# A change to a kernel

A Trainium2 kernel in raw Bass. Each change is traced through the code before it is run; then its result is given, and at the end why.

## The inputs

The reference program's inputs, by name, type and shape:

~~~text
L0_attn_x: float32 [8, 256, 128]
L0_attn_Wz: float32 [128, 128]
L0_attn_bz: float32 [128]
L0_attn_Wh: float32 [128, 128]
L0_attn_bh: float32 [128]
L0_ffn_Wqkv: float32 [6, 128, 3072]
L0_ffn_q_scale: float32 [6, 64]
L0_ffn_k_scale: float32 [6, 64]
L0_ffn_Wo: float32 [6, 1024, 128]
L0_ffn_ln_g: float32 [6, 128]
L0_ffn_ln_b: float32 [6, 128]
L0_ffn_W1: float32 [6, 128, 682]
L0_ffn_b1: float32 [6, 682]
L0_ffn_W2: float32 [6, 341, 128]
L0_ffn_b2: float32 [6, 128]
L1_attn_Wqa: float32 [128, 64]
L1_attn_Wqb: float32 [64, 128]
L1_attn_Wkva: float32 [128, 32]
L1_attn_Wkvb: float32 [32, 64]
L1_attn_Wout: float32 [128, 128]
L1_attn_bout: float32 [128]
L1_ffn_W1: float32 [8, 128, 512]
L1_ffn_b1: float32 [8, 512]
L1_ffn_W2: float32 [8, 512, 128]
L1_ffn_b2: float32 [8, 128]
L1_ffn_Wg: float32 [128, 8]
L1_ffn_bg: float32 [8]
~~~

## The kernel

This version passes the check below. Parts that the changes do not touch are left out, as marked.

~~~python
import math
from contextlib import ExitStack
import numpy as np
import concourse.bass as bass
from concourse import mybir
from concourse.bass import ds
F32 = mybir.dt.float32
BF16 = mybir.dt.bfloat16
I32 = mybir.dt.int32
U32 = mybir.dt.uint32
ALU = mybir.AluOpType
ACT = mybir.ActivationFunctionType
AX = mybir.AxisListType
P = 128
D = 128
NB, SEQ = 8, 256
NT = SEQ // P
DEPTH = 6
# ... lines 19 to 32 left out
NE, DFF = 8, 512
EC = DFF // P
TILES = NB * NT
NSLOT = 2
ROWN = D + 4
# ... lines 38 to 61 left out
class Signal:
    def __init__(self, sem, per=1, credit=0):
        self.sem, self.per, self.credit = sem, per, credit
    def after(self, n, k=None):
        return (n + self.credit) * self.per + (self.per if k is None else k) if self.per > 1 else n + self.credit + 1
    def start(self, eng):
        if self.credit:
            eng.sem_inc(self.sem, self.credit * self.per)
def steps(eng, count, lag):
    for s in range(lag):
        yield s, (lambda d, s=s: s >= d)
# ... lines 73 to 75 left out
        yield s, (lambda d, s=s: s - d < count)
def mixed_kernel(nc, A, out):
    with ExitStack() as ctx:
        def sb(name, shape, dt=F32):
            return ctx.enter_context(nc.sbuf_tensor(name, shape, dt))
        def sig(name, per=1, credit=0):
            return Signal(ctx.enter_context(nc.semaphore(name)), per, credit)
        bank = [ctx.enter_context(nc.psum_tensor(f"bank{i}", [P, 512], F32)) for i in range(8)]
        const = sb("const", [P, CONST_N])
        def cst(name):
            a, b = CONST_COLS[name]
            return const[:, a:b] if b <= CONST_N else late_const[:, a - CONST_N:b - CONST_N]
        ident = cst("ident")
# ... lines 89 to 93 left out
        xT = sb("xT", [P, NB * SEQ])
        uT = sb("uT", [P, NB * SEQ])
        lns = sb("lns", [P, SEQ])
# ... lines 97 to 135 left out
        w2 = sb("w2", [P, FC, D])
        lngb = sb("lngb", [P, 2])
        b1c = sb("b1c", [P, 2, FC])
        b2c = sb("b2c", [P, 1])
        gs = sb("gs", [P, FC, SEQ])
# ... lines 141 to 147 stand in the diff
        conesb = sb("conesb", [P, GRP, 32])
        cnb = sb("cnb", [P, KVH, GRP])
        late = kBD[:, :, :, :, :].rearrange("p h q e k -> p (h q e k)")
        ckm = late[:, 0:2048].rearrange("p (j k) -> p j k", j=2 * GRP)
        ct = late[:, 2048:3072].rearrange("p (m k) -> p m k", m=2)
        cq = late[:, 3072:3584]
# ... lines 154 to 156 left out
        late = attT[:, :, :].rearrange("p c k -> p (c k)")
        con, crd = late[:, 0:SEQ], late[:, SEQ:2 * SEQ]
# ... lines 159 to 166 left out
        dix, dixf = sb("dix", [P, NT, 8], U32), sb("dixf", [P, NSLOT, NT])
        ddiff, dexp, dden = sb("ddiff", [P, NT]), sb("dexp", [P, NT]), sb("dden", [P, NT])
        dwT = xn1[0:NE, :]
        late_const = kr[:, :, :, :].rearrange("p u h d -> p (u h d)")[:, 0:LATE_N]
        wA = sb("wA", [P, NB * NT, NE])
        acc = sb("acc", [P, NB * SEQ])
        late = vBD[:, :, :, :, :, :].rearrange("p h w e q d -> p (h w e q d)")
        we = late.rearrange("p (e m f) -> p e m f", e=NE, m=2)
        b1e = sb("b1e", [P, NE, EC])
        late = kBD[:, :, :, :, :].rearrange("p h q e k -> p (h q e k)")
# ... lines 177 to 182 left out
        late = ob[:, :, :, :].rearrange("p m h d -> p (m h d)")
        b1buf = [late[:, EC * k:EC * (k + 1)] for k in range(3)]
        ybase = late[:, 16:16 + NBUF]
        yidx = ybase.bitcast(U32)
# ... lines 187 to 193 stand in the diff
        count = late[:, 224:224 + NE]
        xg = [x[:, :, :, :].rearrange("p m h d -> p (m h d)")[:, 0:NSLOT * NT * ROWN].rearrange("p (m t c) -> p m t c", m=NSLOT, t=NT)
              for x in (t1, t2)]
        xnG = uT[:, 0:SEQ]
        gst, gmv, gve, gy = wst[:, 0:NT, :], wmv[:, 0:NT, :], wve[:, 0:NT], wy[:, 0:NT]
        late = pr[:, :, :, :].rearrange("p m h d -> p (m h d)")
        over = late[:, 256:256 + NE * TILES].rearrange("p (e k) -> p e k", e=NE)
        ntile = late[:, 384:384 + NE]
# ... lines 202 to 218 left out
        ln_in = sig("ln_in", credit=1)
        ln_t1 = sig("ln_t1", credit=1)
        ln_tok = sig("ln_tok", credit=1)
        ln_stats = sig("ln_stats", credit=1)
# ... lines 223 to 253 left out
        add_u = sig("add_u")
        cswap = sig("cswap")
        lat_mm, lat_ev, c_pq, c_pk, c_pv = (sig(x, credit=2) for x in ("lat_mm", "lat_ev", "c_pq", "c_pk", "c_pv"))
        c_mq, c_mk, c_cq, c_ck, cv_ev, c_cv = (sig(x, credit=2) for x in ("c_mq", "c_mk", "c_cq", "c_ck", "cv_ev", "c_cv"))
        c_ckm = sig("c_ckm", per=2)
        c_s, c_max, c_exp, c_pt = (sig(x, credit=12) for x in ("c_s", "c_max", "c_exp", "c_pt"))
        c_pta, c_ptd = sig("c_pta", credit=6), sig("c_ptd", credit=6)
        c_vz, c_one = sig("c_vz"), sig("c_one")
# ... lines 262 to 268 stand in the diff
        d_ln, d_ch, d_tab = sig("d_ln", per=LN_STEPS), sig("d_ch", per=GATE_STEPS, credit=1), sig("d_tab")
        g_rs, g_back, g_out = sig("g_rs", per=2), sig("g_back"), sig("g_out")
        xg_set, xg_sent = sig("xg_set", per=2), sig("xg_sent", per=16 * NSLOT * NT)
# ... lines 272 to 290 left out
        LN_C = DEPTH * NB
        def hold(eng):
            eng.sem_inc(held.sem, 1)
# ... lines 294 to 313 left out
        def wide_rsqrt(pool, w):
            pool.wait_ge(w_mv.sem, w_mv.after(w))
            pool.tensor_scalar(wve[:, :], wmv[:, :, 1], EPS, 1.0, ALU.add, ALU.mult).then_inc(w_rs.sem, 1)
# ... lines 317 to 326 left out
        def ln_turn_in(pe, i, src, dst):
            pe.wait_ge(ln_in.sem, ln_in.after(i))
            pe.wait_ge(ln_tok.sem, ln_tok.after(i - 1))
            for t in range(NT):
                mm = pe.transpose(dst[:, t * P:(t + 1) * P], src[:, t * P:(t + 1) * P], ident)
            mm.then_inc(ln_t1.sem, 1)
        def ln_keep(act, i, src, dst):
            act.wait_ge(ln_t1.sem, ln_t1.after(i))
            act.wait_ge(ln_stats.sem, ln_stats.after(i - 1))
            act.activation(dst, src, ACT.Copy).then_inc(ln_tok.sem, 1)
        def ln_turn_out(pe, i, dst):
            pe.wait_ge(ln_stats.sem, ln_stats.after(i))
# ... lines 339 to 342 left out
        def ln_moments(dve, i, src):
            dve.wait_ge(ln_tok.sem, ln_tok.after(i))
# ... lines 345 to 353 left out
        def ln_rsqrt(pool, i):
            pool.wait_ge(ln_mv.sem, ln_mv.after(i))
            pool.wait_ge(ln_stats.sem, ln_stats.after(i - 1))
            hold(pool)
            pool.tensor_scalar(lnve[:, :], lnmv[:, :, 1], EPS, 1.0, ALU.add, ALU.mult).then_inc(ln_ve.sem, 1)
            pool.wait_ge(ln_ve.sem, ln_ve.after(i))
            pool.tensor_tensor(lny[:, :], lnve[:, :], mhalf[:, 0:NT], ALU.pow).then_inc(ln_rs.sem, 1)
        def ln_normalise(dve, i, src):
# ... lines 362 to 366 left out
            ins.then_inc(ln_stats.sem, 1)
        def ln_negate(pool, i):
            pool.wait_ge(ln_rs.sem, ln_rs.after(i))
            hold(pool)
            pool.tensor_scalar(lnve[:, :], lnmv[:, :, 0], -1.0, 0.0, ALU.mult, ALU.add).then_inc(ln_ng.sem, 1)
            pool.wait_ge(ln_ng.sem, ln_ng.after(i, 1))
            pool.tensor_tensor(lnnb[:, :], lnve[:, :], lny[:, :], ALU.mult).then_inc(ln_ng.sem, 1)
        def ln_scale(act, i):
# ... lines 375 to 377 left out
            ins.then_inc(ln_stats.sem, 1)
        def seq_cols(b, n=SEQ, off=0):
            return ds(b * SEQ + off, n) if not isinstance(b, int) else slice(b * SEQ + off, b * SEQ + off + n)
        def shifted_copy(pool, dst, b, part, n):
            h = D // 2
            pool.tensor_copy(dst[:, 1:SEQ], uT[:, seq_cols(b, SEQ - 1)]).then_inc(part.sem, 1)
# ... lines 384 to 447 left out
        def layers_pe(pe):
            pe.matmul(bank[5][:, :], ident, cst("rot"), start=True, stop=True).then_inc(s_set.sem, 1)
# ... lines 450 to 628 left out
        def norms(dve, i):
# ... lines 630 to 632 left out
            def link(ins):
                nonlocal k
                k += 1
                ins.then_inc(nr.sem, 1)
                if k < NR_STEPS:
                    dve.wait_ge(nr.sem, nr.after(i, k))
# ... lines 639 to 646 left out
        def layers_dve(dve):
            for i, j, live, has, unit in units(dve):
# ... lines 649 to 665 left out
                if has(F_P):
                    _, slot, n = unit(F_P)
                    par = slot % 2
# ... lines 669 to 672 left out
                if j == UPB and live(2):
                    m = i - 2
                    for c in range(FC):
                        dve.wait_ge(g_act.sem, g_act.after(m, c + 1))
                        dve.scalar_tensor_tensor(out=hT[0:FSZ[c], c, :], in0=up[c][0:FSZ[c], 0:SEQ],
                                                 scalar=b1c[0:FSZ[c], 0, c:c + 1], in1=gs[0:FSZ[c], c, :],
                                                 op0=ALU.add, op1=ALU.mult).then_inc(h_mul.sem, 1)
# ... lines 680 to 686 left out
                if has(F_P):
                    _, slot, n = unit(F_P)
                    par = slot % 2
                    dve.wait_ge(o_mm.sem, o_mm.after(n))
                    dve.wait_ge(p_inv.sem, p_inv.after(n))
                    dve.tensor_tensor(ob[:, par], bank[7][:, :].rearrange("p (h d) -> p h d", h=HH),
                                      rinv[:, par, :].unsqueeze(2).broadcast_to([P, HH, DH]), ALU.mult).then_inc(o_norm.sem, 1)
                if has(F_Q):
                    _, slot, n = unit(F_Q)
                    dve.wait_ge(sq_half.sem, sq_half.after(n))
                    dve.tensor_reduce(ss[:, slot, :], sqh[:, :, :], AX.X, ALU.add).then_inc(ss_red.sem, 1)
# ... lines 698 to 710 left out
        def turn_tables(pool, i):
            pool.wait_ge(ld_rot.sem, ld_rot.after(i >> 3))
            pool.wait_ge(k_mul.sem, k_mul.after(UPB * i - 1))
            for t in range(NT):
                ins = pool.tensor_tensor(rot[:, t], rot_base[:, t], qks[:, :, :], ALU.mult)
            ins.then_inc(tabs.sem, 1)
        def layers_pool(pool):
# ... lines 718 to 721 left out
            for i, j, live, has, unit in units(pool):
# ... lines 723 to 725 left out
                if j == UPB and live(-1):
                    pool.wait_ge(v_mm.sem, v_mm.after(UPB * i + UPB - 1))
                    pool.wait_ge(f_res.sem, f_res.after(i + 1 - NB))
                    hold(pool)
                    shifted_copy(pool, xs, (i + 1) & 7, xs_part, i + 1).then_inc(xs_in.sem, 1)
                if has(F_T):
                    it, slot, n = unit(F_T)
                    pool.wait_ge(nr.sem, nr.after(it))
                    for r, add, norm, half in ((qr, q_add, q_norm, 0), (kr, k_add, k_norm, 1)):
                        x = r[:, slot].rearrange("p (h d) -> p h d", d=DH) if half == 0 else r[:, slot]
                        pool.wait_ge(add.sem, add.after(n))
                        pool.tensor_tensor(x, x, rn[:, slot, half * HH:(half + 1) * HH].unsqueeze(2).broadcast_to([P, HH, DH]),
                                           ALU.mult).then_inc(norm.sem, 1)
                if j == 1 and live(2):
                    m = i - 2
                    pool.wait_ge(u_res.sem, u_res.after(2 * m + 1))
                    pool.wait_ge(ln_t1.sem, ln_t1.after(m - 1))
                    hold(pool)
                    shifted_copy(pool, lns, m & 7, ln_part, m).then_inc(ln_in.sem, 1)
# ... lines 745 to 767 left out
        def load_rot(sp, layer):
            half = DH // 2
            sp.wait_ge(tabs.sem, tabs.after(layer * NB - 1))
            hold(sp)
            for m, name in ((0, "L0_ffn_q_scale"), (2, "L0_ffn_k_scale")):
                v = load_row(layer, name)
                sp.dma_start(qks[:, m, :], v.broadcast_to([P, DH])).then_inc(ld_rot.sem, 16)
                sp.dma_start(qks[:, m + 1, 0:half], v[:, half:DH].broadcast_to([P, half])).then_inc(ld_rot.sem, 16)
                sp.dma_start(qks[:, m + 1, half:DH], v[:, 0:half].broadcast_to([P, half])).then_inc(ld_rot.sem, 16)
        def load_qkv(sp, layer, h):
            sp.wait_ge(v_mm.sem, v_mm.after((layer * NB - 1) * UPB + 2 * h + 1))
# ... lines 779 to 782 left out
        def load_wo(sp, layer, h):
            sp.wait_ge(y_mm.sem, y_mm.after((layer * NB - 1) * 2 + h))
# ... lines 785 to 787 left out
        def load_up(sp, layer):
            sp.wait_ge(h_mul.sem, h_mul.after(layer * NB - 1))
# ... lines 790 to 799 left out
        def load_down(sp, layer):
            sp.wait_ge(f_res.sem, f_res.after(layer * NB - 1))
# ... lines 802 to 808 left out
        def blank_rows(sp, part):
            n = NROWS // P // BLANKS
            dst = rows.rearrange("(r p) c -> p r c", p=P)[:, part * n:(part + 1) * n, :]
            sp.dma_start(dst, blank.unsqueeze(1).broadcast_to([P, n, ROWN])).then_inc(ld_late.sem, 16)
# ... lines 813 to 848 left out
        def layers_sp(sp):
# ... lines 850 to 853 left out
            with sp.Fori(0, DEPTH - 1) as layer:
                layer_sp(sp, layer, False)
            layer_sp(sp, DEPTH - 1, True)
        def tail_loads(sp):
            def load(dst, src, **how):
                sp.dma_start(dst, src, **how).then_inc(ld_tail.sem, 16)
            load(wqa[:, :], A["L1_attn_Wqa"])
            load(wqb[:, 0, :], A["L1_attn_Wqb"])
# ... lines 862 to 868 stand in the diff
            load(bgb[:, :], A["L1_ffn_bg"].rearrange("(o e) -> o e", o=1).broadcast_to([P, NE]))
        def swap_weights(dve):
            dve.wait_ge(ld_tail.sem, 16 * TAIL_LOADS)
            dve.tensor_copy(wvb[:, :].rearrange("k (r d) -> k r d", r=KVH), wkvn[:, :, :, 1])
            dve.tensor_copy(wkb[:, 0, :].rearrange("k (r j d) -> k r j d", r=KVH, j=GRP),
                            wkvn[:, :, :, 0].unsqueeze(2).broadcast_to([KVL, KVH, GRP, QD])).then_inc(cswap.sem, 1)
# ... lines 875 to 879 left out
        def xcols(t):
            return xT[:, t * P:(t + 1) * P]
# ... lines 882 to 930 left out
        def gru_dve(dve):
# ... lines 932 to 936 left out
            for g in range(NGR):
                dve.wait_ge(x_turned.sem, g + 1)
                dve.tensor_copy(xT[:, g * GW:(g + 1) * GW], bank[g][:, :]).then_inc(x_kept.sem, 1)
            dve.wait_ge(x_kept.sem, NGR)
            dve.wait_ge(ld_gru.sem, 16 * 4)
            def scan(g):
# ... lines 943 to 945 left out
                dve.tensor_scalar(za, zs, -1.0, 1.0, ALU.mult, ALU.add).then_inc(gru_a.sem, 1)
                dve.scalar_tensor_tensor(out=zb, in0=bank[2 * (g % 2) + 1][:, :], scalar=bzh[:, 1:2], in1=zs,
                                         op0=ALU.add, op1=ALU.mult).then_inc(gru_b.sem, 1)
# ... lines 949 to 970 left out
            wide_normalise(dve, 1, xtok, wnorm)
        QUADS = ((0, 0, GRP, 1), (1, 0, 2, 2), (1, 2, 2, 2))
# ... lines 973 to 1002 stand in the diff
        def gate_normalise(dve, c, p, again):
            dve.wait_ge(g_rs.sem, g_rs.after(c))
            if again:
                dve.wait_ge(xg_sent.sem, xg_sent.after(c - 2))
            for t in range(NT):
                ins = dve.tensor_scalar(xg[p][:, 0, t, 0:D], tokens(c)[:, t, :], gmv[:, t, 0:1], gy[:, t:t + 1],
                                        ALU.subtract, ALU.mult)
            ins.then_inc(d_ln.sem, 1)
# ... lines 1011 to 1021 stand in the diff
            for t in range(NT):
                mm = pe.transpose(bank[2][:, t * P:(t + 1) * P], xg[p][:, 0, t, 0:D], ident)
            mm.then_inc(g_back.sem, 1)
        def choose_logits(pe, g):
            pe.wait_ge(g_out.sem, g_out.after(g))
            pe.wait_ge(d_ch.sem, d_ch.after(g - 1, PLACE))
            for t in range(NT):
                mm = pe.matmul(bank[3][:, t * NE:(t + 1) * NE], xnG[:, t * P:(t + 1) * P], wg[:, :], start=True, stop=True)
# ... lines 1030 to 1043 stand in the diff
        def choose_bias(dve, g):
            dve.wait_ge(d_lmm.sem, d_lmm.after(g))
            link(dve, dve.tensor_tensor(dlg[:, :, :], bank[3][:, 0:NT * NE].rearrange("p (t e) -> p t e", t=NT),
                                        bgb[:, :].unsqueeze(1).broadcast_to([P, NT, NE]), ALU.add), g, LOGIT)
# ... lines 1048 to 1085 stand in the diff
                    pool.indirect_dma_start(rows[:, :], bass.IndirectOffsetOnAxis(ap=slot_u[p][:, k:k + 1], axis=0),
                                            xg[p][:, m, t, :], None).then_inc(xg_sent.sem, 16)
        def lat_pe(pe):
            low, high = bank[0][:, 0:SEQ], bank[0][:, SEQ:2 * SEQ]
# ... lines 1090 to 1106 left out
            def turns(a, m, g):
                for r in range(KVH):
                    G = NG * a + KVH * m + r
# ... lines 1110 to 1119 stand in the diff
                        mm = pe.transpose(bank[2 + r % 2][:, q * P:(q + 1) * P], cp[:, r, q * P:(q + 1) * P], ident)
                    mm.then_inc(c_pt.sem, 1)
            def values(a, m):
                t, j0, nh, nk = QUADS[m]
                n = NQ * a + m
                pe.wait_ge(c_pta.sem, c_pta.after(2 * n + 1))
                pe.wait_ge(c_ptd.sem, c_ptd.after(2 * n + 1))
# ... lines 1127 to 1129 left out
                for x in range(4):
                    j, kb = j0 + x // nk, x % nk
                    for o, ones in ((0, False), (SEQ, True)):
                        for r in range(KVH):
                            mm = pe.matmul(bank[1][32 * r:32 * r + 32, o + t * P:o + (t + 1) * P],
                                           conesb[:, j, :] if ones else cvj[:, kb, r, j, :], cpT[r][:, x * P:(x + 1) * P],
                                           start=(m == 0 and x == 0 and not ones), stop=(x == 3), skip_group_check=True)
                mm.then_inc(c_o.sem, 1)
            pe.wait_ge(ld_tail.sem, 16 * TAIL_LOADS)
# ... lines 1139 to 1168 stand in the diff
                            if live(0):
                                pe.wait_ge(ln_tok.sem, ln_tok.after(LN_C + s))
                            for t in range(NT):
                                mm = pe.matmul(high[:, t * 32:(t + 1) * 32], ckva[:, t * P:(t + 1) * P], wvb[:, :], start=True, stop=True)
                            mm.then_inc(c_pv.sem, 1)
                    if m == 1:
                        if live(0):
                            if live(1):
                                pe.wait_ge(cv_ev.sem, cv_ev.after(a))
                            ln_turn_out(pe, LN_C + s, high)
                        if live(1):
                            values(a, 0)
                        if live(2):
                            pe.wait_ge(c_nrm.sem, c_nrm.after(c))
                            if live(0):
                                pe.wait_ge(ln_out.sem, ln_out.after(LN_C + s))
                            elif live(1):
# ... lines 1186 to 1193 stand in the diff
                            pe.wait_ge(lat_ev.sem, lat_ev.after(s))
                            for x in range(2):
                                mm = pe.matmul(bank[0][:, x * SEQ:(x + 1) * SEQ], wkb[:, x, :], ckva[:, :], start=True, stop=True)
# ... lines 1197 to 1206 left out
                    if m == 1 and live(0):
                        pe.wait_ge(ln_out.sem, ln_out.after(LN_C + s))
                        if live(2):
                            pe.wait_ge(c_res.sem, c_res.after(c))
                        pe.matmul(low[0:QL, :], wqa[:, :], xnT[:, :], start=True, stop=True)
# ... lines 1212 to 1218 stand in the diff
                    if m == 0 and live(3):
                        act.wait_ge(g_back.sem, g_back.after(s - 3))
                        act.wait_ge(d_lmm.sem, d_lmm.after(s - 4))
# ... lines 1222 to 1228 left out
                    for r in range(KVH):
# ... lines 1230 to 1240 left out
                        if r == 0 and m == 1 and live(0):
                            act.wait_ge(ln_t2.sem, ln_t2.after(LN_C + s))
                            act.wait_ge(lat_mm.sem, lat_mm.after(s - 1))
                            act.activation(xnT[:, :], bank[0][:, SEQ:2 * SEQ], ACT.Copy).then_inc(ln_out.sem, 1)
                    if m == 2 and live(3):
                        act.wait_ge(d_ch.sem, d_ch.after(s - 3, DIFF))
                        act.activation(dexp[:, :], ddiff[:, :], ACT.Exp).then_inc(d_e.sem, 1)
                    if live(1):
# ... lines 1249 to 1253 left out
                        for r in (0, 2):
                            act.wait_ge(c_pt.sem, c_pt.after(NG * a + KVH * m + r))
# ... lines 1256 to 1271 stand in the diff
                        ln_normalise(dve, LN_C + s, tokens(s))
                    if live(1):
                        for r in range(KVH):
                            G = NG * a + KVH * m + r
# ... lines 1276 to 1281 stand in the diff
                        if live(2):
                            dve.wait_ge(c_o.sem, c_o.after(NQ * c + 2))
                            dve.reciprocal(crd, bank[1][:, SEQ:2 * SEQ]).then_inc(c_nrm.sem, 1)
                            dve.wait_ge(c_nrm.sem, c_nrm.after(c, 1))
# ... lines 1286 to 1293 stand in the diff
                    if m == 2 and live(0):
# ... lines 1295 to 1300 stand in the diff
                    if live(1):
# ... lines 1302 to 1313 stand in the diff
            pool.memset(conesb[:, :, :], 0.0).then_inc(c_one.sem, 1)
            pool.wait_ge(c_one.sem, 1)
# ... lines 1316 to 1318 left out
            pool.wait_ge(add_u.sem, 1)
# ... lines 1320 to 1322 left out
            def prepare(s, par):
                def mask_keys(k0):
                    pool.tensor_tensor(ckm[:, par * GRP:(par + 1) * GRP, k0:k0 + P], ck[:, k0:k0 + P].unsqueeze(1).broadcast_to([P, GRP, P]),
                                       cst("rowmask").unsqueeze(2).broadcast_to([P, GRP, P]), ALU.mult).then_inc(c_ckm.sem, 1)
# ... lines 1327 to 1331 left out
                pool.wait_ge(c_mq.sem, c_mq.after(s))
                pool.tensor_tensor(cq[:, par * SEQ:(par + 1) * SEQ], ct[:, 0, 0:SEQ], ct[:, 0, SEQ:], ALU.add).then_inc(c_cq.sem, 1)
                mask_keys(P)
            def values(s):
                pool.wait_ge(cv_ev.sem, cv_ev.after(s))
                hold(pool)
# ... lines 1338 to 1347 stand in the diff
                if live(2):
                    gate_rsqrt(pool, s - 2)
                if live(0):
                    prepare(s, par)
# ... lines 1352 to 1358 stand in the diff
                    mm = pe.transpose(bank[4 + g][0:NE, t * P:(t + 1) * P], wA[:, g * TG + t, :], ident)
                mm.then_inc(d_wT.sem, 1)
# ... lines 1361 to 1372 left out
        def gate_dve(dve):
            k = 0
            def step(ins):
                nonlocal k
                k += 1
# ... lines 1378 to 1384 stand in the diff
            step(dve.tensor_tensor_scan(tend, cst("ones")[:, 0:NE], ntile, 0.0, ALU.mult, ALU.add))
            tile = cst("tile").unsqueeze(2).broadcast_to([P, NTL, NE])
            step(dve.tensor_tensor(past, tile, tend.unsqueeze(1).broadcast_to([P, NTL, NE]), ALU.is_ge))
            step(dve.tensor_reduce(tex, past, AX.X, ALU.add))
            step(dve.tensor_tensor(past, past, ntile.unsqueeze(1).broadcast_to([P, NTL, NE]), ALU.mult))
            step(dve.tensor_reduce(tst, past, AX.X, ALU.add))
            step(dve.tensor_tensor(tst, cst("tile"), tst, ALU.subtract))
# ... lines 1392 to 1400 left out
        def sorted_sp(sp):
            sp.wait_ge(d_tab.sem, TABLE)
            sp.wait_ge(xg_sent.sem, xg_sent.after(NB - 1))
            for i in range(NTL):
# ... lines 1405 to 1408 left out
                sp.dma_start(rowbuf[i % NBUF], rows[ds(row, P), :]).then_inc(e_row[i % NBUF].sem, 16)
# ... lines 1410 to 1422 left out
        def sorted_pe(pe):
            pe.wait_ge(d_acc.sem, d_acc.after(NGR - 1))
            for i in range(NTL + 2):
                if i < NTL:
# ... lines 1427 to 1429 left out
                    pe.transpose(bank[i % 2][:, 0:P], rowbuf[i % NBUF][:, 0:D], ident).then_inc(e_turn.sem, 1)
# ... lines 1431 to 1449 left out
        def sorted_act(act):
            act.preload_act_table(ACT.Gelu)
            for i in range(NTL + 1):
# ... lines 1453 to 1461 left out
                if i:
# ... lines 1463 to 1466 left out
                    act.activation(ybuf[n % NBUF], bank[4 + n % 2][:, 0:P], ACT.Identity,
                                   scale=rowbuf[n % NBUF][:, D + 2:D + 3]).then_inc(e_y.sem, 1)
        def sorted_dve(dve):
            dve.wait_ge(ld_exp.sem, 16 * (NE + 1))
            for i in range(NTL):
# ... lines 1472 to 1474 left out
                dve.tensor_copy(wbuf[i % 3], we[:, ds(e, 1), :, :].rearrange("p e m f -> p (e m f)")).then_inc(e_w.sem, 1)
                if i >= 3:
                    dve.wait_ge(e_gelu.sem, i - 2)
                dve.tensor_copy(b1buf[i % 3], b1e[:, ds(e, 1), :].rearrange("p e c -> p (e c)")).then_inc(e_w.sem, 1)
# ... lines 1479 to 1486 left out
                dve.scalar_tensor_tensor(out=yidx[:, i % NBUF:i % NBUF + 1], in0=r[:, D + 1:D + 2], scalar=float(i),
                                         in1=r[:, D:D + 1], op0=ALU.mult, op1=ALU.add).then_inc(e_idx.sem, 1)
# ... lines 1489 to 1504 left out
        def _(sp):
            for x in credited["sp"]:
                x.start(sp)
            sp.dma_start(const[:, :], A["const"][:, 0:CONST_N]).then_inc(ld_const.sem, 16)
            sp.dma_start(xtok[:, :, :], A["L0_attn_x"].rearrange("b (t p) d -> p (b t) d", p=P)).then_inc(ld_x.sem, 16)
            for m, (w, b) in enumerate((("L0_attn_Wz", "L0_attn_bz"), ("L0_attn_Wh", "L0_attn_bh"))):
                sp.dma_start(wzh[:, m, :], A[w]).then_inc(ld_gru.sem, 16)
                sp.dma_start(bzh[:, m:m + 1], A[b].rearrange("(p o) -> p o", o=1), allow_slow_non_contiguous=True).then_inc(ld_gru.sem, 16)
            tail_loads(sp)
            layers_sp(sp)
            sp.wait_ge(y_mm.sem, y_mm.after(DEPTH * NB * 2 - 1))
            sp.dma_start(late_const, A["const"][:, CONST_N:]).then_inc(ld_late.sem, 16)
            sp.dma_start(we[:, :, 0, :], A["L1_ffn_W1"].rearrange("e p f -> p e f")).then_inc(ld_exp.sem, 16)
            for e in range(NE):
                sp.dma_start(we[:, e, 1, :].rearrange("p (c d) -> p c d", c=EC),
                             A["L1_ffn_W2"][e].rearrange("(c p) d -> p c d", p=P)).then_inc(ld_exp.sem, 16)
            sorted_sp(sp)
        @block.gpsimd
        def _(pool):
# ... lines 1524 to 1531 left out
            pool.tensor_copy(causal[:, :, :], cst("causal").rearrange("p (t q) -> p t q", t=NT)).then_inc(cast_done.sem, 1)
            pool.tensor_copy(identb[:, :], ident).then_inc(cast_done.sem, 1)
# ... lines 1534 to 1613 left out
    put("region", np.tile(np.repeat(np.arange(NE, dtype=f32) * (REGION * P), NT), (P, 1)))
    put("same", np.tile((np.arange(NT) > 0).astype(f32), (P, NE)))
# ... lines 1616 to 1626 left out
def kernel(**inputs):
# ... lines 1628 to 1632 left out
    A = {}
    for name, a in arrays.items():
        A[name] = nc.dram_tensor(f"in_{name}_dram", a.shape, mybir.dt.from_np(a.dtype), kind="ExternalInput").ap()
# ... lines 1636 to 1639 left out
~~~

## The check

Each version is built for the chip and then run in the instruction-level simulator with its race detector on. The run must end, and the outputs must be finite and agree with the reference within bounds. A version can fail by a data race, a semaphore race, a deadlock, NaN or inf, wrong values, a read of memory that it has not written, or a refusal by the build. The simulator fills memory that was never written with NaN and refuses most reads of bytes that still belong to an earlier tile.

## Change 1, to the kernel above

~~~diff
--- before.py
+++ after.py
@@ -141,7 +141,7 @@
         hT = sb("hT", [P, FC, SEQ])
         wqa, wqb, wkva = sb("wqa", [P, QL]), sb("wqb", [QL, 2, P]), sb("wkva", [P, KVL])
         wkvn, wkb, wvb = sb("wkvn", [KVL, KVH, QD, 2]), sb("wkb", [KVL, 2, P]), sb("wvb", [KVL, KVH * QD])
-        wout, boutr = sb("wout", [P, D]), sb("boutr", [1, D])
+        wout, boutb = sb("wout", [P, D]), sb("boutb", [P, D])
         cqa, ckva = sb("cqa", [QL, SEQ]), sb("ckva", [KVL, SEQ])
         ck = sb("ck", [P, SEQ])
         cvn = sb("cvn", [P, NT, KVH, QD])
@@ -187,7 +187,8 @@
         oh = late[:, 32:64].rearrange("p (m t e) -> p m t e", m=NSLOT, t=NT)
         spot = late[:, 64:96].rearrange("p (m t e) -> p m t e", m=NSLOT, t=NT)
         dwx = late[:, 96:128].rearrange("p (m t e) -> p m t e", m=NSLOT, t=NT)
-        member, run, cum, place, total = (late[:, 128 + 16 * k:144 + 16 * k] for k in range(5))
+        member, run, cum, place = (late[:, 128 + 16 * k:144 + 16 * k] for k in range(4))
+        member_run = late[:, 128:160]
         slot = late[:, 208:212].rearrange("p (m t) -> p m t", m=NSLOT)
         dpx = late[:, 212:216].rearrange("p (m t) -> p m t", m=NSLOT)
         slot_u = [late[:, 216 + 4 * k:220 + 4 * k].bitcast(U32) for k in range(2)]
@@ -262,7 +263,7 @@
         c_o = sig("c_o")
         c_nrm = sig("c_nrm", per=2, credit=2)
         c_y, c_res = sig("c_y"), sig("c_res", credit=3)
-        LN_STEPS, LOGIT, DIFF, MEMBER, PLACE, RUN, ROW_SET, GATE_STEPS = 3, 1, 3, 7, 9, 10, 17, 19
+        LN_STEPS, LOGIT, ROWS, ROW_SET, ROWS_END, DIFF, MEMBER, PLACE, GATE_STEPS = 3, 1, 1, 9, 12, 14, 18, 20, 20
         TABLE = 12
         ld_late = sig("ld_late")
         d_lmm, d_e, d_count = sig("d_lmm", credit=1), sig("d_e"), sig("d_count")
@@ -862,7 +863,7 @@
             load(wkva[:, :], A["L1_attn_Wkva"])
             load(wkvn[:, :, :, :], A["L1_attn_Wkvb"].rearrange("k (r d m) -> k r d m", r=KVH, d=QD))
             load(wout[:, :], A["L1_attn_Wout"])
-            load(boutr[:, :], A["L1_attn_bout"].rearrange("(o d) -> o d", o=1))
+            load(boutb[:, :], A["L1_attn_bout"].rearrange("(o d) -> o d", o=1).broadcast_to([P, D]))
             load(b1e[:, :, :].rearrange("p e c -> p (e c)"), A["L1_ffn_b1"].rearrange("e (c p) -> p (e c)", p=P), allow_slow_non_contiguous=True)
             load(b2e[:, :], A["L1_ffn_b2"])
             load(wg[:, :], A["L1_ffn_Wg"])
@@ -973,30 +974,22 @@
         NQ = len(QUADS)
         NG = NQ * KVH
         C_LAG = 4
-        def pairs(eng):
-            for s in range(C_LAG):
-                yield s, s % 2, (lambda d, s=s: s >= d)
-            with eng.Fori(C_LAG // 2, NB // 2) as h:
-                for u in range(2):
-                    yield 2 * h + u, u, (lambda d: True)
-            for s in range(NB, NB + C_LAG):
-                yield s, s % 2, (lambda d, s=s: s - d < NB)
+        def pairs():
+            for s in range(NB + C_LAG):
+                yield s, s % 2, (lambda d, s=s: 0 <= s - d < NB)
         def tokens(s):
             return acc[:, seq_cols(s)].rearrange("p (t d) -> p t d", t=NT)
         def gate_moments(dve, c):
             dve.wait_ge(c_res.sem, c_res.after(c))
-            hold(dve)
             for t in range(NT):
                 ins = dve.bn_stats(gst[:, t, :], tokens(c)[:, t, :])
             ins.then_inc(d_ln.sem, 1)
             dve.wait_ge(d_ln.sem, d_ln.after(c, 1))
-            hold(dve)
             for t in range(NT):
                 ins = dve.bn_aggr(gmv[:, t, :], gst[:, t, :])
             ins.then_inc(d_ln.sem, 1)
         def gate_rsqrt(pool, c):
             pool.wait_ge(d_ln.sem, d_ln.after(c, 2))
-            hold(pool)
             pool.tensor_scalar(gve, gmv[:, :, 1], EPS, 1.0, ALU.add, ALU.mult).then_inc(g_rs.sem, 1)
             pool.wait_ge(g_rs.sem, g_rs.after(c, 1))
             pool.tensor_tensor(gy, gve, mhalf[:, 0:NT], ALU.pow).then_inc(g_rs.sem, 1)
@@ -1011,11 +1004,9 @@
         def twin_rows(pool, c, p, again):
             if again:
                 pool.wait_ge(xg_sent.sem, xg_sent.after(c - 2))
-                hold(pool)
-            pool.tensor_copy(xg[p][:, :, :, D:D + 2],
+                pool.tensor_copy(xg[p][:, :, :, D:D + 2],
                              cst("dest").rearrange("p (m t c) -> p m t c", m=NSLOT, t=TILES)[:, :, ds(c * NT, NT), :]).then_inc(xg_set.sem, 1)
             pool.wait_ge(d_ln.sem, d_ln.after(c))
-            hold(pool)
             pool.tensor_copy(xg[p][:, 1, :, 0:D], xg[p][:, 0, :, 0:D]).then_inc(xg_set.sem, 1)
         def choose_turn(pe, g, p):
             pe.wait_ge(d_ln.sem, d_ln.after(g))
@@ -1030,14 +1021,9 @@
             mm.then_inc(d_lmm.sem, 1)
         def choose_counts(pe, g):
             pe.wait_ge(d_ch.sem, d_ch.after(g, MEMBER))
-            pe.wait_ge(d_ch.sem, d_ch.after(g - 1, RUN))
             w = NE * NT
-            pe.matmul(bank[3][:, 0:w], ident, cst("region"), start=True, stop=False)
-            for t in range(NT):
-                earlier = run.rearrange("p (e t) -> p e t", e=NE)[:, :, t].unsqueeze(2).broadcast_to([P, NE, NT])
-                pe.matmul(bank[3][:, 0:w], cst("ones"), earlier, start=False, stop=False)
-            pe.matmul(bank[3][:, 0:w], cst("later"), member, start=False, stop=True)
-            pe.matmul(bank[3][:, w:2 * w], cst("ones"), member, start=True, stop=True).then_inc(d_count.sem, 1)
+            pe.matmul(bank[3][:, 0:2 * w], cst("ones"), member_run, start=True, stop=False)
+            pe.matmul(bank[3][:, w:2 * w], cst("later"), member, start=False, stop=True).then_inc(d_count.sem, 1)
         def link(dve, ins, g, k):
             ins.then_inc(d_ch.sem, 1)
             dve.wait_ge(d_ch.sem, d_ch.after(g, k))
@@ -1048,38 +1034,39 @@
         def choose_member(dve, g):
             for t in range(NT):
                 ins = dve.max(dmx[:, t, :], dlg[:, t, :])
-            link(dve, ins, g, 2)
+            link(dve, ins, g, ROWS_END + 1)
             link(dve, dve.tensor_tensor(ddiff[:, :], dmx[:, :, 1], dmx[:, :, 0], ALU.subtract), g, DIFF)
-            hold(dve)
             for t in range(NT):
                 ins = dve.max_index(dix[:, t, :], dmx[:, t, :], dlg[:, t, :])
-            link(dve, ins, g, 4)
-            link(dve, dve.tensor_copy(dixf[:, :, :].rearrange("p m t -> p t m"), dix[:, :, 0:NSLOT]), g, 5)
+            link(dve, ins, g, DIFF + 1)
+            link(dve, dve.tensor_copy(dixf[:, :, :].rearrange("p m t -> p t m"), dix[:, :, 0:NSLOT]), g, DIFF + 2)
             link(dve, dve.tensor_tensor(oh, cst("iota").unsqueeze(1).unsqueeze(1).broadcast_to([P, NSLOT, NT, NE]),
-                                        dixf[:, :, :].unsqueeze(3).broadcast_to([P, NSLOT, NT, NE]), ALU.is_equal), g, 6)
+                                        dixf[:, :, :].unsqueeze(3).broadcast_to([P, NSLOT, NT, NE]), ALU.is_equal), g, DIFF + 3)
             link(dve, dve.tensor_tensor(member.rearrange("p (e t) -> p t e", e=NE), oh[:, 0], oh[:, 1], ALU.add), g, MEMBER)
         def choose_place(dve, g):
             w = NE * NT
             dve.wait_ge(d_count.sem, d_count.after(g))
-            link(dve, dve.tensor_tensor_scan(cum, cst("same"), bank[3][:, w:2 * w], 0.0, ALU.mult, ALU.add), g, 8)
-            link(dve, dve.tensor_tensor(place, bank[3][:, 0:w], cum, ALU.add), g, PLACE)
+            link(dve, dve.tensor_tensor_scan(cum, cst("same"), bank[3][:, 0:w], 0.0, ALU.mult, ALU.add), g, MEMBER + 1)
+            link(dve, dve.tensor_tensor(place, bank[3][:, w:2 * w], cum, ALU.add), g, PLACE)
         def choose_rows(dve, g, p):
-            link(dve, dve.tensor_tensor(run, run, member, ALU.add), g, RUN)
+            k = g + 1
             link(dve, dve.tensor_tensor(spot, oh, place.rearrange("p (e t) -> p t e", e=NE).unsqueeze(1).broadcast_to([P, NSLOT, NT, NE]),
-                                        ALU.mult), g, 11)
-            link(dve, dve.tensor_reduce(slot, spot, AX.X, ALU.add), g, 12)
-            link(dve, dve.tensor_copy(slot_u[p], slot.rearrange("p m t -> p (m t)")), g, 13)
+                                        ALU.mult), k, ROWS + 1)
+            link(dve, dve.tensor_reduce(slot, spot, AX.X, ALU.add), k, ROWS + 2)
+            link(dve, dve.tensor_copy(slot_u[p], slot.rearrange("p m t -> p (m t)")), k, ROWS + 3)
             dve.wait_ge(d_e.sem, d_e.after(g))
-            link(dve, dve.tensor_scalar(dden[:, :], dexp[:, :], 1.0, None, ALU.add), g, 14)
-            link(dve, dve.reciprocal(dpx[:, 0, :], dden[:, :]), g, 15)
-            link(dve, dve.tensor_tensor(dpx[:, 1, :], dexp[:, :], dpx[:, 0, :], ALU.mult), g, 16)
-            link(dve, dve.tensor_copy(xg[p][:, :, :, D + 2], dpx), g, ROW_SET)
-            link(dve, dve.tensor_tensor(dwx, oh, dpx.unsqueeze(3).broadcast_to([P, NSLOT, NT, NE]), ALU.mult), g, 18)
-            link(dve, dve.tensor_tensor(wA[:, ds(g * NT, NT), :], dwx[:, 0], dwx[:, 1], ALU.add), g, GATE_STEPS)
+            link(dve, dve.tensor_scalar(dden[:, :], dexp[:, :], 1.0, None, ALU.add), k, ROWS + 4)
+            link(dve, dve.reciprocal(dpx[:, 0, :], dden[:, :]), k, ROWS + 5)
+            link(dve, dve.tensor_tensor(dpx[:, 1, :], dexp[:, :], dpx[:, 0, :], ALU.mult), k, ROWS + 6)
+            link(dve, dve.tensor_tensor(dwx, oh, dpx.unsqueeze(3).broadcast_to([P, NSLOT, NT, NE]), ALU.mult), k, ROWS + 7)
+            link(dve, dve.tensor_copy(xg[p][:, :, :, D + 2], dpx), k, ROW_SET)
+            link(dve, dve.tensor_tensor(wA[:, ds(g * NT, NT), :], dwx[:, 0], dwx[:, 1], ALU.add), k, ROW_SET + 1)
+            link(dve, dve.tensor_tensor(run, run, member, ALU.add), k, ROW_SET + 2)
+            link(dve, dve.tensor_tensor(run.rearrange("p (e t) -> p e t", e=NE), run.rearrange("p (e t) -> p e t", e=NE),
+                                        member.rearrange("p (e t) -> p e t", e=NE)[:, :, ::-1], ALU.add), k, ROWS_END)
         def send_rows(pool, g, p):
             pool.wait_ge(xg_set.sem, xg_set.after(g))
-            pool.wait_ge(d_ch.sem, d_ch.after(g, ROW_SET))
-            hold(pool)
+            pool.wait_ge(d_ch.sem, d_ch.after(g + 1, ROW_SET))
             for m in range(NSLOT):
                 for t in range(NT):
                     k = m * NT + t
@@ -1110,10 +1097,10 @@
                     pe.wait_ge(c_exp.sem, c_exp.after(G))
                     if g is not None and (m, r) == (0, 0):
                         pe.wait_ge(g_out.sem, g_out.after(g))
+                    if g is not None and g >= 1 and (m, r) == (0, 1):
+                        pe.wait_ge(d_ch.sem, d_ch.after(g - 1, PLACE))
                     if g is not None and (m, r) == (1, 1):
                         pe.wait_ge(d_ch.sem, d_ch.after(g, LOGIT))
-                    if g is not None and (m, r) == (2, 1):
-                        pe.wait_ge(d_ch.sem, d_ch.after(g, PLACE))
                     ev, n = (c_pta, c_ptd)[r % 2], 2 * (NQ * a + m) + r // 2
                     pe.wait_ge(ev.sem, ev.after(n - 1))
                     for q in range(4):
@@ -1139,30 +1126,32 @@
             pe.wait_ge(cast_done.sem, 2)
             pe.wait_ge(cswap.sem, 2)
             pe.wait_ge(c_one.sem, 2)
-            pe.wait_ge(add_u.sem, 1)
             pe.wait_ge(ld_late.sem, 16 * (BLANKS + 1))
-            for s, par, live in pairs(pe):
+            for s, par, live in pairs():
                 a, c = s - 1, s - 2
                 for m in range(NQ):
                     if live(1):
                         scores(a, 1 - par, m)
-                    if live(3):
-                        if m == 0:
-                            n = NQ * (s - 2) + 2 if live(2) else NQ * NB - 1
+                    if m == 0 and live(4):
+                        n = NQ * c + 2 if live(2) else NQ * NB - 1
+                        pe.wait_ge(c_ptd.sem, c_ptd.after(2 * n + 1))
+                        choose_counts(pe, s - 4)
+                    if m == 1 and live(3):
+                        n = NQ * a if live(1) else NQ * NB - 1
+                        pe.wait_ge(c_ptd.sem, c_ptd.after(2 * n + 1))
+                        choose_logits(pe, s - 3)
+                    if m == 0:
+                        if live(0):
+                            pe.wait_ge(add_u.sem, add_u.after(s))
+                            pe.wait_ge(c_mq.sem, c_mq.after(s - 1))
+                            pe.wait_ge(ln_tok.sem, ln_tok.after(LN_C + s - 1))
+                            for t in range(NT):
+                                mm = pe.transpose(low[:, t * P:(t + 1) * P], xcols(s * NT + t), ident)
+                            mm.then_inc(ln_t1.sem, 1)
+                        if live(3):
+                            n = NQ * c + 2 if live(2) else NQ * NB - 1
                             pe.wait_ge(c_pta.sem, c_pta.after(2 * n + 1))
                             choose_turn(pe, s - 3, 1 - par)
-                        if m == 1:
-                            n = NQ * a if live(1) else NQ * NB - 1
-                            pe.wait_ge(c_ptd.sem, c_ptd.after(2 * n + 1))
-                            choose_logits(pe, s - 3)
-                        if m == 2:
-                            n = NQ * a + 1 if live(1) else NQ * NB - 1
-                            pe.wait_ge(c_ptd.sem, c_ptd.after(2 * n + 1))
-                            choose_counts(pe, s - 3)
-                    if m == 0:
-                        if live(0):
-                            pe.wait_ge(c_mq.sem, c_mq.after(s - 1))
-                            ln_turn_in(pe, LN_C + s, lns, low)
                         if live(2):
                             values(c, 2)
                         if live(1):
@@ -1186,8 +1175,7 @@
                                 pe.wait_ge(cv_ev.sem, cv_ev.after(a))
                             for t in range(NT):
                                 y = low[:, t * P:(t + 1) * P]
-                                pe.matmul(y, cst("ones")[0:1, :], boutr[:, :], start=True, stop=False)
-                                mm = pe.matmul(y, con[:, t * P:(t + 1) * P], wout[:, :], start=False, stop=True)
+                                mm = pe.matmul(y, con[:, t * P:(t + 1) * P], wout[:, :], start=True, stop=True)
                             mm.then_inc(c_y.sem, 1)
                     if m == 2:
                         if live(0):
@@ -1212,7 +1200,7 @@
                         pe.matmul(high[0:KVL, :], wkva[:, :], xnT[:, :], start=True, stop=True).then_inc(lat_mm.sem, 1)
         def lat_act(act):
             act.preload_act_table(ACT.Exp)
-            for s, par, live in pairs(act):
+            for s, par, live in pairs():
                 a = s - 1
                 for m in range(NQ):
                     t, j0, nh, nk = QUADS[m]
@@ -1256,16 +1244,15 @@
                             act.activation(cpT[r], bank[2][:, :], ACT.Copy).then_inc(c_pta.sem, 1)
         def lat_dve(dve):
             dve.wait_ge(f_res.sem, f_res.after(DEPTH * NB - 1))
-            dve.tensor_tensor(xT[:, :], xT[:, :], uT[:, :], ALU.add).then_inc(add_u.sem, 1)
-            dve.wait_ge(add_u.sem, 1)
+            def add_stream(b):
+                x = xT[:, seq_cols(b)]
+                dve.tensor_tensor(x, x, uT[:, seq_cols(b)], ALU.add).then_inc(add_u.sem, 1)
+            add_stream(0)
             dve.wait_ge(ld_tail.sem, 16 * TAIL_LOADS)
             dve.wait_ge(ld_late.sem, 16 * (BLANKS + 1))
-            dve.memset(run, 0.0)
-            for s, par, live in pairs(dve):
+            dve.tensor_scalar(run, cst("region"), ident[:, 0:1], None, ALU.mult)
+            for s, par, live in pairs():
                 a, c = s - 1, s - 2
-                if live(0):
-                    dve.wait_ge(ln_t1.sem, ln_t1.after(LN_C + s - 1))
-                    dve.tensor_copy(lns[:, :], xT[:, seq_cols(s)]).then_inc(ln_in.sem, 1)
                 for m in range(NQ):
                     t, j0, nh, nk = QUADS[m]
                     if m == 1 and live(0):
@@ -1276,6 +1263,10 @@
                             dve.wait_ge(c_s.sem, c_s.after(G))
                             dve.tensor_reduce(cnb[:, r, 0:nh], bank[4 + r][:, :].rearrange("p (h k) -> p h k", h=nh), AX.X,
                                               ALU.max, negate=True).then_inc(c_max.sem, 1)
+                            if m == 0 and r == 1 and live(4):
+                                choose_place(dve, s - 4)
+                    elif m == 0 and live(4):
+                        choose_place(dve, s - 4)
                     if m == 0:
                         if live(0):
                             ln_moments(dve, LN_C + s, tokens(s))
@@ -1286,8 +1277,12 @@
                             dve.tensor_tensor(con, bank[1][:, 0:SEQ], crd, ALU.mult).then_inc(c_nrm.sem, 1)
                     if m == 1 and live(3):
                         choose_bias(dve, s - 3)
-                    if m == 2 and live(3):
-                        choose_place(dve, s - 3)
+                    elif m == 1 and live(4):
+                        dve.sem_inc(d_ch.sem, LOGIT)
+                    if m == 1 and live(4):
+                        choose_rows(dve, s - 4, par)
+                    elif m == 1 and live(3):
+                        dve.sem_inc(d_ch.sem, ROWS_END - ROWS)
                     if m == 1 and live(2):
                         dve.wait_ge(c_y.sem, c_y.after(c))
                         dve.tensor_tensor(acc[:, seq_cols(c)], bank[0][:, 0:SEQ], acc[:, seq_cols(c)], ALU.add).then_inc(c_res.sem, 1)
@@ -1295,6 +1290,9 @@
                         dve.wait_ge(c_pk.sem, c_pk.after(s))
                         dve.wait_ge(c_ck.sem, c_ck.after(s - 1))
                         dve.tensor_tensor(ct[:, 1, :], bank[0][:, :], rope, ALU.mult).then_inc(c_mk.sem, 1)
+                    if m == 2 and live(3):
+                        choose_member(dve, s - 3)
+                    if m == 2 and live(0):
                         dve.wait_ge(c_pq.sem, c_pq.after(s))
                         dve.wait_ge(c_cq.sem, c_cq.after(s - 1))
                         dve.tensor_tensor(ct[:, 0, :], bank[0][:, :], rope, ALU.mult).then_inc(c_mq.sem, 1)
@@ -1302,12 +1300,12 @@
                         for r in (1, 3):
                             dve.wait_ge(c_pt.sem, c_pt.after(NG * a + KVH * m + r))
                             dve.tensor_copy(cpT[r], bank[3][:, :]).then_inc(c_ptd.sem, 1)
+                            if m == 0 and r == 1 and live(-1):
+                                add_stream(s + 1)
+                    elif m == 0 and live(-1):
+                        add_stream(s + 1)
                     if m == 1 and live(2):
                         gate_moments(dve, c)
-                    if m == 1 and live(3):
-                        choose_member(dve, s - 3)
-                    if m == 2 and live(3):
-                        choose_rows(dve, s - 3, 1 - par)
                     if m == 2 and live(2):
                         gate_normalise(dve, c, par, live(4))
         def lat_pool(pool):
@@ -1338,10 +1336,13 @@
                 for j in range(GRP):
                     ins = pool.tensor_copy(cvj[:, :, :, j, j * QD:(j + 1) * QD], cvn[:, :, :, :])
                 ins.then_inc(c_cv.sem, 1)
-            for s, par, live in pairs(pool):
+            for s, par, live in pairs():
                 if live(0):
                     ln_rsqrt(pool, LN_C + s)
                 if live(1):
+                    pool.wait_ge(ln_stats.sem, ln_stats.after(LN_C + s - 1))
+                    x = tokens(s - 1)
+                    pool.tensor_tensor(x, x, boutb[:, :].unsqueeze(1).broadcast_to([P, NT, D]), ALU.add)
                     values(s - 1)
                 if live(4):
                     send_rows(pool, s - 4, par)
@@ -1352,7 +1353,7 @@
                 if live(2):
                     twin_rows(pool, s - 2, par, live(4))
         def gate_pe(pe):
-            pe.wait_ge(d_ch.sem, d_ch.after(NB - 1))
+            pe.wait_ge(d_ch.sem, d_ch.after(NB, ROWS_END))
             pe.matmul(bank[3][:, 0:NE * NT], cst("ones"), run, start=True, stop=True).then_inc(d_count.sem, 1)
             for g in range(NGR):
                 for t in range(TG):
@@ -1378,7 +1379,8 @@
                 ins.then_inc(d_tab.sem, 1)
                 dve.wait_ge(d_tab.sem, k)
             dve.wait_ge(d_count.sem, d_count.after(NB))
-            step(dve.tensor_reduce(count, bank[3][:, 0:NE * NT].rearrange("p (e t) -> p e t", e=NE), AX.X, ALU.add))
+            step(dve.tensor_tensor(count, bank[3][:, 0:NE * NT].rearrange("p (e t) -> p e t", e=NE)[:, :, 0],
+                                   cst("region").rearrange("p (e t) -> p e t", e=NE)[:, :, 0], ALU.subtract))
             step(dve.tensor_tensor(over, count.unsqueeze(2).broadcast_to([P, NE, TILES]),
                                    cst("fill").unsqueeze(1).broadcast_to([P, NE, TILES]), ALU.is_gt))
             step(dve.tensor_reduce(ntile, over, AX.X, ALU.add))
~~~

### Trace

1. The hunks in order.
 - `boutr [1, D]` becomes `boutb [P, D]`.
 - `total` is dropped, and `member_run = late[:, 128:160]` is added.
 - The step constants of `d_ch` are renumbered, with `GATE_STEPS` 20.
 - The load of `boutb` is broadcast.
 - `pairs` becomes an unrolled Python range over s = 0..11, and the `hold` calls go.
 - `twin_rows`: the copy of `cst("dest")` into `xg[p][..., D:D+2]`, with its `xg_set` increment, moves under `if again:`.
 - `choose_counts`: two matmuls into bank 3.
 - `choose_member`, `choose_place`, `choose_rows`: new step numbers; `run` is updated twice.
 - `send_rows` waits at `g + 1`.
 - `lat_pe`: the gate work is shifted (turn and logits at s-3, counts at s-4), the transposes read `xcols`, and the bias matmul is gone.
 - `lat_dve`: `add_stream` per stream; `run` is seeded from `region`; the order changes.
 - `lat_pool`: adds `boutb` to `tokens(s - 1)`.
 - `gate_pe` and the table: a new final wait, and `count` by subtraction.

2. Space. `boutr` has one partition, but its D*4 = 512 bytes are already reserved on all partitions. `boutb` takes the same 512 bytes. `member_run` is a view of `member` (128:144) and `run` (144:160), which are adjacent. No growth. The source is broadcast over 128 rows, and `TAIL_LOADS` still counts one load. Closed.

3. `d_ch`, per 20 and credit 1: `after(g, k) = (g + 1) * 20 + k`, starting at 20.
 - s = 3, m = 1: `choose_bias(0)` reaches 21 = after(0,1). The branch `sem_inc(d_ch.sem, ROWS_END - ROWS)` adds 11, giving 32. At m = 2, `choose_member(0)` gives 33, 34 (DIFF), 35, 36, 37, 38 (MEMBER).
 - s = 4, m = 0: `choose_place(0)` gives 39 and 40 (PLACE). At m = 1, bias(1) gives 41 = after(1,1). `choose_rows(0)` with k = 1 gives 42..52, with 49 = after(1, ROW_SET) and 52 = after(1, 12).
 - s = 11: `sem_inc(LOGIT)`, then `choose_rows(7)` ends at after(8, 12), which `gate_pe` awaits.
 Every `link` waits for its own value before the next increment, so the immediate `sem_inc` cannot overtake one in flight. Closed.

4. Does bank 3 accumulate correctly? `matmul(bank[3][:, 0:2 * w], cst("ones"), member_run, start=True...)` clears the bits, writes columns 0:32 and sets their bits. The second matmul with `start=False` adds `later` into 16:32. The Trainium skill (PSUM page) states that a matmul without the first flag adds where the bit is set. So 0:16 holds the tile counts for `cum`, and 16:32 holds region + earlier counts + later·member. `run` is seeded as `region` times column 0 of the identity, so its partition sum is `region` once. The two updates add `member` and its t-reversal, giving each (e, t) both tiles' counts. `count` subtracts `region` at t = 0. Values agree.

5. Do `oh`, `member` and `dexp` survive until their shifted reads? `choose_rows(dve, s - 4, par)` runs at m = 1, and the next `choose_member` at m = 2 of the same s. Exp of the next group waits on its DIFF, later still. `slot_u[p]` and `xg[p]` use par = s % 2 = g % 2, and buffer reuse is held by `xg_sent.after(c - 2)` in `gate_normalise`. Closed.

6. `add_stream(0)` precedes the loop. `add_stream(s + 1)` runs at m = 0 for s = 0..6, making 8 increments in all. PE waits `add_u.after(s)` = s + 1 before transposing `xcols`. `xnG` is `uT[:, 0:SEQ]`, written at s = 3 or later, while stream 0 was read first. Lines 1320 to 1322, after Pool's wait on `add_u` 1, are left out and are not guessed at.

7. The Pool add of `boutb` has no increment. Is it ordered before DVE adds into the same `acc` columns? `values(s - 1)` follows it on Pool and ends with the `c_cv` increment. PE needs that for the value product, and DVE waits `c_y` after `c_o`. The Trainium skill (GPSIMD reference) says an instruction completes when all eight cores are done, and each core takes its share in order, so the later completion covers the add. The moments' and normalise reads are covered by the wait on `ln_stats`.

8. `twin_rows`. Both the `xg_sent` wait and the `dest` copy now stand in `if again:`. The call is `twin_rows(pool, s - 2, par, live(4))`. For c = 0 (s = 2) and c = 1 (s = 3), `live(4)` is false. For c = 2..7 (s = 4..9) it is true. Increments of `xg_set`: 1, 1, then 2 for each of six groups. After c = 1 the total is 2, and after c = 7 it is 14.

9. Who needs them? `pool.wait_ge(xg_set.sem, xg_set.after(g))`, with per = 2 and credit 0, is 2g + 2. Pool issues `send_rows(s - 4)` before `twin_rows(s - 2)`.
 - s = 4, g = 0: needs 2, has 1 + 1 = 2, passes.
 - s = 5, g = 1: needs 4, has 4.
 - s = 9, g = 5: needs 12, has 12.
 - s = 10, g = 6: needs 14; twin_rows(7) at s = 9 made it 14, passes.
 - s = 11, g = 7: needs 16, has 14. `live(2)` is false from s = 10 on, so no later `twin_rows` exists.
 The shortfall is hidden while the twins run one group ahead, and it is met on the last group. The printed code has no other increment of `xg_set`, and `credit` is 0, so `start` adds none.

10. Could anything release it? Pool is the waiter and the only printed incrementer. It stops before the four indirect DMAs of group 7. `sorted_sp` then waits `xg_sent.after(NB - 1)` for ever, and the sorted expert phase gets no rows.

11. The other effect of the same move: groups 0 and 1 carry columns D and D+1 of `xg[0]` and `xg[1]` that `dest` never set, leaving what `t1` and `t2` held. The scatter index comes from `slot_u`, so those four DMAs per group still hit valid rows. D and D+1 are used only by `yidx` in `sorted_dve`, whose rows arrive after the `xg_sent` wait that never passes. The wrong destinations are real but never reached.

12. Ranking. The counts of `d_ch`, bank 3, `add_u` and the `boutb` add close on the printed lines. The certain fault on every schedule is `xg_set` stopping at 14 against a wait for 16 in `send_rows(7)`. The stale destination columns lie behind it. The forecast is a hang.

Verdict before the run: it deadlocks (chance of passing: 3 in 100).

### Result

The version deadlocked.

~~~text
DeadlockException: Deadlock detected!
simulate(): machine quiescent with 11 timeline(s) still parked — deadlock:
  The program has branches, so an instruction said to be still to come may never run.
  Core 0: PL is stuck at I-2369 (EventSemaphore, just before kernel.py:1073): xg_set (Sem227) is 14 and must be >= 16. Everything found on this core that adds to it has run; PL I-2353 (TensorCopy, kernel.py:1010) is the last in program order.
  Core 0: ACT is stuck at I-4053 (EventSemaphore, just before kernel.py:1461): e_up (Sem246) is 0 and must be >= 1. PE I-11374 (Matmult, kernel.py:1440) would add 1, but comes 6 instructions after I-11366, where PE is stuck; 38 more instructions would add to it.
  Core 0: SP is stuck at I-856 (TensorLoad, kernel.py:1407): xg_sent (Sem228) is 448 and must be >= 512. PL I-2372 (DMACopy, kernel.py:1073) would add 16, but comes 2 instructions after I-2369, where PL is stuck; 3 more instructions would add to it.
  Core 0: DVE is stuck at I-6333 (TensorCopy, kernel.py:1484): e_turn (Sem243) is 0 and must be >= 1. PE I-11366 (Matmult, kernel.py:1432) would add 1, but PE is stuck at it; 38 more instructions would add to it.
  Core 0: PE is stuck at I-11366 (Matmult, kernel.py:
~~~

## Trying a fix

Steps 8 and 9 found this: PL at I-2369 waits for `xg_set` 16 and has 14, because `twin_rows` skipped its `dest` copy for groups 0 and 1. The copy and its increment must run for every group; only the `xg_sent` wait belongs under `if again:`.

~~~diff
--- before.py
+++ after.py
@@ -1005,5 +1005,5 @@
             if again:
                 pool.wait_ge(xg_sent.sem, xg_sent.after(c - 2))
-                pool.tensor_copy(xg[p][:, :, :, D:D + 2],
+            pool.tensor_copy(xg[p][:, :, :, D:D + 2],
                              cst("dest").rearrange("p (m t c) -> p m t c", m=NSLOT, t=TILES)[:, :, ds(c * NT, NT), :]).then_inc(xg_set.sem, 1)
             pool.wait_ge(d_ln.sem, d_ln.after(c))
~~~

Each of the eight groups now adds 2 to `xg_set`, so group 7 finds 16, and both buffers get their destination columns before the first send. No space or new wait is added. The risk is what the hang hid: the last send, the final `run` total, the table, the sorted phase and the value comparison had not run. The counts of the last send and of the final `run` total close on the printed lines. Chance of passing: 88 in 100.

The patched version passed the check.

The pass bears out that the skipped copy, with its increment, was the only fault that the check finds in the changed version; the patched version was not run on a chip. One sentence above is wrong: the final `run` total and the table had already been computed in the run that hung. The message shows SP waiting for `xg_sent`, and in `sorted_sp` that wait comes after the wait for `d_tab` at `TABLE`, whose first step needs the count that `gate_pe` takes from `run`. What the hang hid was the last send, the sorted phase beyond its first waits and the value comparison. The patch cures the fault: groups 0 and 1 get both their increments and their destination columns. It gives up only the move of the copy under `if again:` and adds no wait. A lower count in `send_rows` would be no place to mend, since it would leave those columns unset.

## Why change 1 failed

The rule that decides the case is the code's own semaphore arithmetic: `after` assumes `per` increments for every group, so a branch that skips one for any group leaves the last wait short, unless something else adds the missing count. Before the change only the `xg_sent` wait and the `hold` stood under `if again:`, and the copy ran for all groups. A chip would wait at the same count and hang (not run).

The trace in hindsight. The forecast was right. Steps 8 and 9 decided it, and step 10's consequence for `sorted_sp` is confirmed by the message. Step 11's "used only by `yidx` in `sorted_dve`" rests on left-out lines; its unset columns for groups 0 and 1 follow from the code, and the patched version sets them. Step 6 left open what Pool does after its wait on `add_u`; the patched version ran with those lines, so the check finds no fault there. The closures on `d_ch`, bank 3 and the `boutb` add also stand in the patched version, which settles them for the simulator only.

To carry over. When an edit moves an instruction with a semaphore increment into or out of a conditional, total the increments over all groups, the ones that skip the branch included, and compare them with each wait up to the last, because a producer that runs ahead can hide a shortfall until the last one.
